# A change to a kernel

A Trainium2 kernel in raw Bass. Each change is traced through the code before it is run; then its result is given, and at the end why.

## The inputs

From the reference program:

~~~python
kernel_name = 'mk_flamingo_gated_d2_seqx_r8_5a30d8'
~~~

The reference program's inputs, by name, type and shape:

~~~text
x: float32 [4, 256, 256]
ctx_2048: float32 [4, 256, 256]
g_xattn: float32 [2]
g_ffn: float32 [2]
L0_xattn_Wq: float32 [256, 256]
L0_xattn_bq: float32 [256]
L0_xattn_Wkv: float32 [256, 512]
L0_xattn_bkv: float32 [512]
L0_xattn_Wp: float32 [256, 256]
L0_xattn_bp: float32 [256]
L0_ffn_router_weight: float32 [32, 256]
L0_ffn_e_bias: float32 [32]
L0_ffn_Wg: float32 [32, 176, 256]
L0_ffn_Wu: float32 [32, 176, 256]
L0_ffn_Wd: float32 [32, 256, 176]
L0_ffn_sWg: float32 [352, 256]
L0_ffn_sWu: float32 [352, 256]
L0_ffn_sWd: float32 [256, 352]
L1_ffn_gate_w: float32 [256, 32]
L1_ffn_wg: float32 [32, 256, 96]
L1_ffn_wu: float32 [32, 256, 96]
L1_ffn_wd: float32 [32, 96, 256]
L1_ffn_sg: float32 [256, 192]
L1_ffn_su: float32 [256, 192]
L1_ffn_sd: float32 [192, 256]
~~~

## The kernel

This version passes the check below. Parts that the changes do not touch are left out, as marked.

~~~python
from contextlib import ExitStack
import concourse.bass as bass
from concourse import mybir
F32 = mybir.dt.float32
F16 = mybir.dt.float16
BF16 = mybir.dt.bfloat16
I32 = mybir.dt.int32
U32 = mybir.dt.uint32
ALU = mybir.AluOpType
ACT = mybir.ActivationFunctionType
AX = mybir.AxisListType
P = 128
T = 1024
NT = T // P
D = 256
KD = D // P
BANK = 512
NH = T // BANK
HEADS0, HD0 = 16, 16
# ... lines 20 to 22 left out
assert PAIRS * HD0 == P and set(zip(Q_PARTS, K_PARTS)) == {(i, j) for i in range(3) for j in range(3)} - {(2, 2)}
# ... lines 24 to 28 left out
TH = NT // 2
# ... lines 30 to 50 left out
        self.engine, self.done, self.count = engine, done, 0
# ... lines 52 to 55 left out
def build(nc, a):
    ctx = ExitStack()
    with ctx:
# ... lines 59 to 62 left out
        psum = ctx.enter_context(nc.psum_tensor("psum", [P, 8, BANK], F32))
        def bank(b, n=1):
            return psum[:, b:b + n, :].rearrange("p b n -> p (b n)")
# ... lines 66 to 73 left out
        oT = sb("oT", [P, KD, T])
        wp = sb("wp", [P, KD, D])
# ... lines 76 to 86 left out
        osb_v = sb("osb_v", [P, 2 * TH * D])
        osb = osb_v[:, 0:TH * D].rearrange("p (t d) -> p t d", t=TH)
        v16 = osb_v[:, TH * D:].bitcast(F16).rearrange("p (t d) -> p t d", t=NT)
        a1pT = (oT[:, :, :].rearrange("p k t -> p (k t)").rearrange("p (j k m) -> p j k m", j=PER_TILE, k=2),
# ... lines 91 to 129 left out
        both = sb("both", [P, IDX, 2, EXPERTS])
# ... lines 131 to 138 left out
        before = sb("before", [P, P])
        ones = sb("ones", [P, P])
# ... lines 141 to 149 left out
        at = {"k": 0, "q": 0}
# ... lines 151 to 158 left out
        k_rows = in_stack("q", NT * HEADS0 * K_SLOTS * HD0, BF16).rearrange("p (x r d) -> p x r d", r=K_SLOTS, d=HD0)
# ... lines 160 to 174 left out
        q_rows = sb("q_rows", [P, NT * HEADS0, PAIRS, HD0], BF16, attention0)
        attention0.close()
        W = sb("W", [P, 44 * 2 * D])
        dn = [v[0:88, i * 2 * D:(i + 1) * 2 * D].rearrange("p (c n) -> p c n", c=2)
              for v in (oT[:, :, :].rearrange("p k t -> p (k t)"), osb_v[:, :]) for i in range(XS_RING // 2)]
# ... lines 180 to 198 left out
        ld = {n: sem("ld_" + n) for n in ("x", "ctxT", "ctok", "wkv", "wq", "wp", "rw", "b", "g")}
# ... lines 200 to 231 left out
        def over_dims(v):
            return v.unsqueeze(2).to_broadcast([P, NT * HEADS0, HD0])
        def q_turned(t, first, n):
            return qstack[:, t // TH, first:first + n, t % TH * P:(t % TH + 1) * P]
        def stack_out(copy, i):
            ps = bank16(4 + i % 4, BF16)
            if i < HEADS0:
                return copy(kstack[:, i, :], ps)
            return copy(q_turned(0, (i - HEADS0) * 8, 8), ps.rearrange("p (h n) -> p h n", h=8))
        def q_tile_turned(pe, ps, t, first, n):
            for i in range(n):
                last = pe.transpose(ps[:, i * P:(i + 1) * P],
                                    q_rows[:, t * HEADS0 + first + i, :, :].rearrange("p r d -> p (r d)"), identb[:, :])
            return last
        with nc.Block() as block:
            @block.sync
            def _(sp):
# ... lines 249 to 260 left out
                sp.dma_start(wp[:, :, :], a["Wp"].rearrange("(k p) n -> p k n", p=P)).then_inc(ld["wp"], 16)
# ... lines 262 to 267 left out
            def _(pool):
# ... lines 269 to 291 left out
                pool.memset(ones[:, :], 1.0)
# ... lines 293 to 303 left out
                pool.affine_select(out=before[:, :], in_=ones[:, :], compare_op=ALU.is_gt, fill=0.0, base=0,
                                   pattern=[[1, P]], channel_multiplier=-1)
            @block.scalar
            def _(act):
# ... lines 308 to 335 left out
                def stacks(first, last):
                    for i in range(first, last):
# ... lines 338 to 348 left out
            def _(dve):
# ... lines 350 to 354 left out
                def evacuate(u, banks, ps, sb_, bias_b):
                    dve.wait_ge(ps, u + 1)
# ... lines 357 to 371 left out
                def repeat(rows, slots, src, part=slice(0, NT * HEADS0)):
                    n, m = part.stop - part.start, len(slots)
                    return dve.tensor_copy(rows[:, part, slots.start:slots.stop, :],
                                           rows[:, part, src:src + 1, :].to_broadcast([P, n, m, HD0]))
# ... lines 376 to 397 left out
                def stacks(first, last):
                    for i in range(first, last):
# ... lines 400 to 402 left out
                quantize(HD0 ** -0.5)
                stacks(0, 10)
                rest(q_rows, 2)
                first, others = slice(0, HEADS0), slice(HEADS0, NT * HEADS0)
                repeat(q_rows, range(1, 3), 0, first)
# ... lines 408 to 412 left out
                repeat(q_rows, range(4, 6), 3, first)
                dve.wait_ge(c1["low"], 2)
                repeat(q_rows, range(7, 8), 6, first).then_inc(c1["rows"], 1)
# ... lines 416 to 422 left out
            def _(pe):
                def project_tokens(act_T, w, ps, banks, turned=None):
                    for u in range(NT // 2):
# ... lines 426 to 432 left out
                        last.then_inc(ps, 1)
# ... lines 434 to 456 left out
                def stack(i):
# ... lines 458 to 460 left out
                    if i < HEADS0:
                        flat = k_rows.rearrange("p (t h) r d -> p t h (r d)", h=HEADS0)
                        for t in range(NT):
                            at_ = slice(t * P, (t + 1) * P)
                            for side in range(2):
                                last = pe.transpose(into[side * P // 2:(side + 1) * P // 2, at_],
                                                    flat[:, t, i, side * HD0:side * HD0 + P // 2], identb[:, :])
# ... lines 468 to 478 left out
                pe.wait_ge(c1["q_sb"], NT // 2)
                for c in range(KD):
                    for t in range(NT):
                        last = pe.transpose(bank16(2 + c, BF16)[:, t * P:(t + 1) * P],
                                            viT[:, c, t * P:(t + 1) * P], identb[:, :])
                    last.then_inc(c1["vt_ps"], 1)
                for i in range(8, HEADS0):
                    stack(i)
                pe.wait_ge(c1["v16"], KD)
                pe.wait_ge(c1["rows"], 2)
                for i in range(HEADS0, STACKS):
                    stack(i)
        UNITS, TILES = (176, 96), (44, 24)
        PART_ROWS, PARTS = (88, 96), (2, 1)
        SHARED = (3, 2)
        SUMMED_ON_PE = (1, 4, 7)
        GATE_SCALE = (2.5, 1.0)
# ... lines 496 to 502 stand in the diff
            for t in range(NT):
                units += [(layer, "shared", t, part) for part in range(SHARED[layer])]
            units += [(layer, "routed", b, 0) for b in range(BLOCKS[layer])]
        FIRST = (0, NT * SHARED[0] + BLOCKS[0])
        LAST = (FIRST[1], len(units))
        def routed(q):
            return units[q][1] == "routed"
        def block_no(q):
            layer, _, b, _ = units[q]
            return layer * BLOCKS[0] + b
        def unit_of_block(n):
            layer = n >= BLOCKS[0]
            return FIRST[layer] + NT * SHARED[layer] + n - layer * BLOCKS[0]
        def ends(q):
            layer, kind, _, part = units[q]
            return kind == "routed" or part == SHARED[layer] - 1
        def item(q):
# ... lines 520 to 546 left out
        c2 = {n: sem("c2_" + n) for n in ("max", "scores", "exp", "p16", "out_ps", "rden", "osb", "q_ps", "q")}
# ... lines 548 to 550 left out
        cp = {n: sem("cp_" + n) for n in (
            "o_ps", "o_sb", "y_ps", "x", "x_ps", "x_sb", "route_ps", "route_sb", "mask", "rank_ps", "ranked", "placed",
            "rep", "rep_ps", "tab")}
        scattered = [sem(f"scattered{i}") for i in range(2)]
        cw = {n: sem("cw_" + n) for n in ("shared", "gu1", "down1")}
        gu0 = [sem(f"cw_gu0_{i}") for i in range(2)]
        xs_in = [sem(f"xs_in{i}") for i in range(XS_RING)]
        dn_in = [sem(f"dn_in{i}") for i in range(XS_RING)]
        y_out = [sem(f"y_out{i}") for i in range(Y_RING)]
        y_in = [sem(f"y_in{i}") for i in range(NT)]
        cf = {n: sem("cf_" + n) for n in (
            "xT_ps", "xT_sb", "g_ps", "s", "h", "hT_ps", "hT_sb", "down", "y_ps", "y_sb", "x_sh", "idx", "half", "pe_sum", "sum")}
        cx = {n: sem("cx_" + n) for n in (
            "scores", "bias", "exp", "rs", "pT_ps", "pT_a", "pT_d", "out_ps", "inv", "out", "x")}
        stored = sem("stored")
        def pT_landed(s):
            return pT_in[s % PT_RING], 16 * (s // PT_RING + 1)
        def y2_landed(layer, t):
            return y_in[t], 16 * (layer + 1)
        def rows_of(layer, t):
# ... lines 571 to 576 stand in the diff
            return slice(t * P, (t + 1) * P)
        with nc.Block() as block:
            @block.sync
            def _(sp):
                def turn(s):
                    sp.wait_ge(c2["p16"], s + 1)
                    if s >= PT_RING:
                        sp.wait_ge(c2["out_ps"], s - PT_RING + 1)
                    sp.dma_start_transpose(pT[:, s % PT_RING, :, :], p16[:, s % P_RING, :]).then_inc(pT_in[s % PT_RING], 16)
                def tiles_in(layer, first, n, done):
                    src = wffn[layer][SHARED[layer] + first:SHARED[layer] + first + n, :, 0:2 * D]
                    at = slice(first * 2 * D, (first + n) * 2 * D)
                    sp.dma_start(W[:, at].rearrange("p (j n) -> p j n", j=n), src.rearrange("j p n -> p j n")).then_inc(done, 16)
                def shared_in(layer):
                    n = SHARED[layer]
                    sp.dma_start(sw[:, 0:n, :], wffn[layer][0:n].rearrange("j p n -> p j n")).then_inc(cw["shared"], 16)
                def table_of(layer, b):
                    n = min(IDX, BLOCKS[layer] - b)
# ... lines 595 to 628 left out
                    sp.dma_start(rows_of(layer, t)[:, 0:k * D], src).then_inc(y_in[t], 16)
                def layer_out(layer):
                    for slot in range(Y_RING):
                        sp.wait_ge(y_out[slot], all_scattered(layer, slot))
                loaded = 0
                for s in range(STEPS):
                    turn(s)
                    if s in SHARED_AT:
                        sp.wait_ge(c2["q_ps"], SHARED_AFTER)
                        part = SHARED_AT.index(s)
                        sp.dma_start(sw[:, part, :], wffn[0][part]).then_inc(cw["shared"], 16)
                    if s in W_AT:
                        sp.wait_ge(c2["scores"], STEPS // 2)
                        tiles_in(0, 16 + W_AT.index(s), 1, gu0[0])
                sp.wait_ge(c2["scores"], STEPS)
                for first in (0, 4, 8, 12, 24, 28, 32, 36, 40):
                    if first == 32:
                        sp.wait_ge(c2["out_ps"], STEPS)
# ... lines 647 to 653 stand in the diff
                    sums_in(0, t)
                shared_in(1)
                for first in range(0, TILES[1], 4):
                    tiles_in(1, first, 4, cw["gu1"])
                sp.wait_ge(cx["pT_ps"], 2 * PAIRS1)
                sp.wait_ge(cf["sum"], NT)
                down1 = wffn[1][SHARED[1]:, :, 2 * D:].rearrange("j (e r) n -> j r e n", r=ROWS)
                for r in range(ROWS):
                    sp.dma_start(dn1[r * TILES[1]:(r + 1) * TILES[1], :, :], down1[:, r, :, :]).then_inc(cw["down1"], 16)
                blocks_in(1)
                layer_out(1)
                o = a["out"].rearrange("(n p) d -> p n d", p=P)
                for t in range(NT):
                    sums_in(1, t)
                for u in range(NT // 2):
                    sp.wait_ge(cf["sum"], NT + 2 * u + 2)
                    sp.dma_start(o[:, UNIT[u], :], x[:, UNIT[u], :]).then_inc(stored, 16)
                sp.wait_ge(stored, 16 * (NT // 2))
            @block.tensor
            def _(pe):
                def scores(s):
                    t, head = step_at(s)
                    if t and head % 8 == 0:
                        pe.wait_ge(c2["q"], 2 * t - 1 + head // 8)
                    if s >= S_RING:
                        pe.wait_ge(c2["exp"], s - S_RING + 1)
                    for n in range(NH):
                        last = pe.matmul(bank(s_bank(s) + n), qstack[:, t // TH, head, t % TH * P:(t % TH + 1) * P],
                                         kstack[:, head, n * BANK:(n + 1) * BANK], start=True, stop=True)
# ... lines 683 to 692 stand in the diff
                        last = pe.matmul(out, unlift[:, :], v, start=False, stop=k == NT - 1)
                    last.then_inc(c2["out_ps"], 1)
                def q_transposed(j):
                    pe.wait_ge(c2["q"], j)
                    if j >= 10:
                        pe.wait_ge(cp["ranked"], j // 2 - 4)
                    q_tile_turned(pe, bank16(1, BF16), 1 + j // 2, j % 2 * 8, 8).then_inc(c2["q_ps"], 1)
                def o_transposed(u):
                    pe.wait_ge(c2["osb"], 2 * u + 2)
                    if u < 3:
                        pe.wait_ge(c2["q"], 10 + 2 * u)
                    if u == NT // 2 - 1:
                        pe.wait_ge(c2["exp"], STEPS)
                    elif u > 0:
                        pe.wait_ge(cp["ranked"], u)
                    ps = bank(post_bank(0, u))
                    for k in range(KD):
                        for i in range(2):
# ... lines 711 to 723 stand in the diff
                    if layer == 1:
                        pe.wait_ge(cp["ranked"], turn_no(1, u) - 1)
                    ps = bank(post_bank(layer, u))
                    for k in range(KD):
                        for i in range(2):
# ... lines 729 to 751 stand in the diff
                        pe.wait_ge(cx["pT_a"], PAIRS1)
                    nb = BLOCKS[layer]
                    for i in range(4):
                        last = pe.matmul(bank(7)[:, i * P:i * P + nb], rep[:, i, :], ident[:, 0:nb], start=True, stop=True)
                    last.then_inc(cp["rep_ps"], 1)
                def x_block_transposed(q):
                    layer, _, b, _ = units[q]
                    n = block_no(q)
                    slot = b % XS_RING
                    pe.wait_ge(xs_in[slot], 16 * ring_turn(layer, b, XS_RING))
                    if b == 0:
                        pe.wait_ge(cp["tab"], layer + 1)
                    if n >= 2:
                        pe.wait_ge(cf["xT_sb"], n - 1)
                    ps = bank((7, 0)[n % 2])
                    for k in range(KD):
                        last = pe.transpose(ps[:, k * P:(k + 1) * P], xs[:, slot, k * P:(k + 1) * P], ident[:, :])
                    last.then_inc(cf["xT_ps"], 1)
# ... lines 770 to 775 left out
                def gate_up(q):
# ... lines 777 to 781 left out
                    if kind == "shared":
                        pe.wait_ge(cw["shared"], 16 * (SHARED[0] + layer))
                        pe.wait_ge(cp["x_sb"], turn_no(layer, index // 2))
                        for k in range(KD):
                            last = pe.matmul(out, xT[:, k, tile_cols(index)], sw[:, part, k * D:(k + 1) * D],
# ... lines 787 to 801 left out
                def h_transposed(q):
# ... lines 803 to 805 left out
                    _, rows, parts = unit_shape(q)
                    for c in range(parts):
                        last = pe.transpose(bank(4)[0:rows, c * P:(c + 1) * P], h[:, q % 2, c * rows:(c + 1) * rows], ident[:, :])
                    last.then_inc(cf["hT_ps"], 1)
                def down(q):
# ... lines 811 to 815 left out
                    _, rows, parts = unit_shape(q)
# ... lines 817 to 819 left out
                    for c in range(parts):
# ... lines 821 to 826 left out
                        last = pe.matmul(out, hT[0:rows, q % 2, c * P:(c + 1) * P], w, start=part == 0 and c == 0,
                                         stop=ends(q) and c == parts - 1)
                    last.then_inc(cf["down"], 1)
                def ffn(layer, i):
                    first, end = FIRST[layer], LAST[layer]
                    q = first + i
# ... lines 833 to 838 left out
                    if first <= q - 1 < end:
                        h_transposed(q - 1)
                    if first <= q - 2 < end:
# ... lines 842 to 878 left out
                                             ctxT[:, k, t * P + j * HD1:t * P + (j + 1) * HD1],
                                             a1pT[t % 2][:, j, k, :], start=k == 0, stop=k == 1, skip_group_check=True)
                    pe.wait_ge(cx["rs"], 2 * t + 2)
                    for m in range(2):
                        for j in range(PER_TILE):
                            at = j % 2 * 2 + m
                            inverse = a1rs[:, (2 * t + j // 2) % A1_RING, at:at + 1]
                            last = pe.matmul(bank(0)[j * HD1:(j + 1) * HD1, D + m * P:D + (m + 1) * P],
                                             inverse.to_broadcast([P, HD1]), ident[:, :], start=True, stop=True,
                                             skip_group_check=True)
                    last.then_inc(cx["out_ps"], 1)
                of_block = {}
                for s in range(S_RING):
                    scores(s)
                for s in range(STEPS + LAG):
                    if s + S_RING < STEPS:
                        scores(s + S_RING)
                    w, at = divmod(s, 2 * HEADS0)
# ... lines 897 to 910 stand in the diff
                        attend(s - LAG)
                    if s == STEPS:
                        pe.wait_ge(c2["exp"], STEPS)
                    if s in (STEPS, STEPS + 1):
                        ffn(0, s - STEPS)
                for i in range(2, LAST[0] - FIRST[0] + 2):
# ... lines 917 to 923 stand in the diff
                        route(0, 3)
                    elif i == 9:
                        rank(0, 3)
                    elif i == 12:
                        spread(0)
                    ffn(0, i)
                for i in range(2 * NT + 7):
                    u, at = divmod(i - 8, 4)
                    if i < 2 * NT:
                        scores1(i)
                    if 2 <= i < 2 * NT + 2:
                        turn1(i - 2, 0)
                        turn1(i - 2, 1)
                    if 4 <= i < 2 * NT + 4 and i % 2 == 0:
                        attend1((i - 4) // 2)
                    if at == 0 and 0 <= u < NT // 2:
                        x_transposed(1, u)
                    elif at == 1 and 0 <= u < NT // 2:
                        route(1, u)
# ... lines 943 to 947 left out
                    if at == 2 and 0 <= u < NT // 2:
                        rank(1, u)
# ... lines 950 to 960 left out
            def _(act):
                def exp(s):
                    t, head = step_at(s)
                    act.wait_ge(c2["max"], s + 1)
                    if s >= 2:
                        act.wait_ge(c2["p16"], s - 1)
                    act.activation(e[:, s % 2, :], bank(s_bank(s), 2), ACT.Exp, bias=nmax[:, s % S_RING:s % S_RING + 1],
                                   accum_out=esum[:, t, head:head + 1]).then_inc(c2["exp"], 1)
                def o_out(u):
                    act.wait_ge(cp["o_ps"], u + 1)
                    for k in range(KD):
                        last = act.activation(oT[:, k, pair_cols(u)], bank(post_bank(0, u))[:, k * D:(k + 1) * D],
# ... lines 973 to 978 left out
                def route_out(layer, u):
                    act.wait_ge(cp["route_ps"], turn_no(layer, u))
# ... lines 981 to 1005 left out
                def ffn(layer, i):
                    first, end = FIRST[layer], LAST[layer]
                    q = first + i
# ... lines 1009 to 1014 left out
                    if first <= q - 2 < end and routed(q - 2):
# ... lines 1016 to 1021 left out
                    for u in range(2):
                        for m in range(2):
                            at = 2 * u + m
                            last = act.activation(a1p[:, n % A1_RING, u, m, :], bank(2 + 2 * (n % 2) + u)[:, m * D:(m + 1) * D],
                                                  ACT.Exp, bias=a1nb[:, n % A1_RING, at:at + 1],
                                                  accum_out=a1sum[:, n % A1_RING, at:at + 1])
                    last.then_inc(cx["exp"], 1)
                def inverse_out1(t):
                    act.wait_ge(cx["out_ps"], t + 1)
                    act.activation(inv1[:, :], bank(0)[:, D:2 * D], ACT.Copy, scale=tgate[:, 1:2]).then_inc(cx["inv"], 1)
                def turned1(n):
                    t = n // 2
                    act.wait_ge(cx["pT_ps"], 2 * n + 2)
                    if t >= 2:
                        act.wait_ge(cx["out_ps"], t - 1)
                    act.activation(a1pT[t % 2][:, n % 2 * 2 + 1, :, :], bank(7).rearrange("p (k m) -> p k m", k=2),
                                   ACT.Copy).then_inc(cx["pT_a"], 1)
                for s in range(STEPS):
# ... lines 1040 to 1052 stand in the diff
                        o_out(3)
                    elif i == 6:
                        norm_apply(act, 6, 3, cn[0]["rstd"], cn[0]["xn"])
                    elif i == 7:
                        x_out(0, 3)
                    elif i == 8:
                        route_out(0, 3)
                    ffn(0, i)
                norm_apply(act, 0, 0, cn[1]["rstd"], cn[1]["xn"], 1)
                norm_apply(act, 1, 1, cn[1]["rstd"], cn[1]["xn"], 1)
                for i in range(2 * NT + 6):
                    u, at = divmod(i - 8, 4)
                    if at == 0 and 0 <= u < NT // 2:
                        norm_apply(act, 2 * u, u, cn[2]["rstd"], cn[2]["xn"])
                    elif at == 1 and 0 <= u < NT // 2:
                        x_out(1, u)
                    if i == 2 * NT + 5:
                        ffn(1, 3)
# ... lines 1071 to 1081 left out
                    if 2 <= i < 2 * NT + 2:
                        turned1(i - 2)
                for i in range(4, LAST[1] - FIRST[1] + 2):
                    ffn(1, i)
            @block.vector
            def _(dve):
                step = Chain(dve, chain["dve"])
                def row_max(s):
                    dve.wait_ge(c2["scores"], s + 1)
                    if s >= S_RING:
                        dve.wait_ge(c2["exp"], s - S_RING + 1)
                    dve.tensor_reduce(nmax[:, s % S_RING:s % S_RING + 1], bank(s_bank(s), 2), AX.X,
                                      ALU.max, negate=True).then_inc(c2["max"], 1)
                def inverse_sum(t):
                    dve.wait_ge(c2["exp"], (t + 1) * HEADS0)
                    dve.reciprocal(rden[:, t, :], esum[:, t, :]).then_inc(c2["rden"], 1)
                def heads(v):
                    return v.rearrange("p (h d) -> p h d", h=HEADS0)
# ... lines 1100 to 1110 stand in the diff
                    norm_stats(dve, step, 2 * u, cn[0]["stats"])
                def over_tokens(v, n):
                    return v.unsqueeze(1).to_broadcast([P, n, EXPERTS])
                def pick_first(values, found, n):
                    for t in range(n):
                        last = dve.max(found[:, t, :], values[:, t, :])
                    step(last)
                def pick_marked(values, found, marked, n):
                    for t in range(n):
                        last = dve.match_replace(marked[:, t, :], found[:, t, :], values[:, t, :], -BIG)
                    step(last)
                def choose0(part, u):
                    sc, sf, ch = score[:, :, :], sfc[:, :, :], chosen[:, :, :]
                    if part == 0:
                        dve.wait_ge(cp["route_sb"], turn_no(0, u))
                        step(dve.tensor_scalar(sc, sc, 0.5, 0.5, ALU.mult, ALU.add))
                        if u == 0:
                            dve.memset(gpad[:, :, GROUPS:], BIG)
                        step(dve.tensor_tensor(sf, sc, over_tokens(eb_b[:, :], 2), ALU.add))
                    elif part == 1:
                        four = sf.rearrange("p t (g i) -> p (t g) i", g=GROUPS)
                        two_of = pairs[:, :, :, :].rearrange("p t g i -> p (t g) i")
                        dve.tensor_tensor(two_of[:, :, 0:3], four[:, :, 0:3], four[:, :, 1:4], ALU.add)
                        dve.tensor_tensor(two_of[:, :, 3:5], four[:, :, 0:2], four[:, :, 2:4], ALU.add)
                        step(dve.tensor_tensor(two_of[:, :, 5:6], four[:, :, 0:1], four[:, :, 3:4], ALU.add))
                    elif part == 2:
                        step(dve.tensor_reduce(gpad[:, :, 0:GROUPS], pairs[:, :, :, :], AX.X, ALU.max))
                        pick_first(gpad, top8, 2)
                    elif part == 3:
                        pick_marked(gpad, top8, gout, 2)
                        step(dve.tensor_tensor(gmask[:, :, :], gout[:, :, 0:GROUPS], gpad[:, :, 0:GROUPS], ALU.not_equal))
                    elif part == 4:
                        step(dve.tensor_tensor(ch.rearrange("p t (g i) -> p (t g) i", g=GROUPS),
                                               sf.rearrange("p t (g i) -> p (t g) i", g=GROUPS),
                                               gmask[:, :, :].rearrange("p t g -> p (t g)").unsqueeze(2)
                                               .to_broadcast([P, 2 * GROUPS, 4]), ALU.mult))
                        pick_first(chosen, top8, 2)
                    elif part == 5:
                        pick_marked(chosen, top8, sfc, 2)
                        dve.tensor_tensor(mask[:, UNIT[u], :], sf, ch, ALU.not_equal).then_inc(cp["mask"], 1)
# ... lines 1151 to 1159 left out
                def place(part, layer, u):
                    k = TOP[layer]
                    here = UNIT[u]
                    flat = "p t e -> p (t e)"
                    if part == 0:
                        dve.wait_ge(cp["mask"], turn_no(layer, u))
                        dve.tensor_tensor_scan(kx[:, :, :].rearrange(flat), restart[:, :, :].rearrange(flat),
                                               mask[:, here, :].rearrange(flat), 0.0, ALU.mult, ALU.add)
                        sc = masked[:, :, 0:EXPERTS] if layer else score[:, :, :]
                        step(dve.tensor_tensor(wgt[:, :, :], mask[:, here, :], sc, ALU.mult))
                        dve.tensor_tensor(xaug[:, here, D:D + EXPERTS], kx[:, :, :],
                                          token_row[:, layer, here].unsqueeze(2).to_broadcast([P, 2, EXPERTS]), ALU.add)
                        step(dve.tensor_reduce(den[:, :], wgt[:, :, :], AX.X, ALU.add))
                    elif part == 1:
                        step(dve.tensor_scalar(den[:, :], den[:, :], 1e-20, None, ALU.add))
                        step(dve.reciprocal(den[:, :], den[:, :]))
                        step(dve.tensor_scalar(den[:, :], den[:, :], tgate[:, 2 + layer:3 + layer], GATE_SCALE[layer],
                                               ALU.mult, ALU.mult))
                        dve.tensor_tensor(xaug[:, here, D + EXPERTS:], wgt[:, :, :],
                                          den[:, :].unsqueeze(2).to_broadcast([P, 2, EXPERTS]), ALU.mult)
                    elif part == 2:
                        dve.wait_ge(cp["rank_ps"], turn_no(layer, u))
                        ps = bank(post_bank(layer, u))
                        step(dve.scalar_tensor_tensor(pos[:, :, :], ps[:, 0:2 * EXPERTS].rearrange("p (t e) -> p t e", t=2), 1.0,
                                                      over_tokens(base[:, u % 2, :], 2), ALU.add, ALU.add))
                        dve.tensor_tensor(base[:, 1 - u % 2, :], base[:, u % 2, :], ps[:, 2 * EXPERTS:3 * EXPERTS],
                                          ALU.add).then_inc(cp["ranked"], 1)
                        step(dve.tensor_tensor(pos[:, :, :], pos[:, :, :], mask[:, here, :], ALU.mult))
                    else:
                        pick_first(pos, posf, 2)
                        dve.tensor_scalar(posi[:, here, 0:k], posf[:, :, 0:k], 1.0, None, ALU.subtract).then_inc(cp["placed"], 1)
                def tables(part, layer):
                    nb = BLOCKS[layer]
                    if part == 0:
# ... lines 1194 to 1198 left out
                        step(dve.tensor_tensor_scan(endb[:, :], ones[:, 0:EXPERTS], nblk[:, :], 0.0, ALU.mult, ALU.add))
# ... lines 1200 to 1204 left out
                        step(dve.scalar_tensor_tensor(junk[:, 1, :], endb[:, :], row_no[:, :], ones[:, 0:EXPERTS], ALU.is_le,
# ... lines 1206 to 1217 left out
                    else:
                        dve.wait_ge(cp["rep_ps"], layer + 1)
                        ps = bank(7)
                        dve.tensor_copy(tab[0:1, 0, 0:nb], ps[0:1, 3 * P:3 * P + nb])
                        dve.tensor_scalar(tab[0:1, 1, 0:nb], ps[0:1, 0:nb], EXPERTS - 1.0, None, ALU.min)
                        dve.tensor_copy(block_expert[:, 0:nb], ps[:, 0:nb])
# ... lines 1224 to 1226 left out
                        step(dve.tensor_scalar(low[:, 0:nb], ps[:, P:P + nb], row_no[:, :], None, ALU.is_le))
                        dve.scalar_tensor_tensor(filled[:, 0:nb], ps[:, 2 * P:2 * P + nb], row_no[:, :], low[:, 0:nb],
# ... lines 1229 to 1244 left out
                def hidden_turned(q):
                    _, rows, parts = unit_shape(q)
# ... lines 1247 to 1249 left out
                    dve.tensor_copy(hT[0:rows, q % 2, 0:parts * P], bank(4)[0:rows, 0:parts * P]).then_inc(cf["hT_sb"], 1)
# ... lines 1251 to 1277 left out
                def ffn(layer, i):
                    first, end = FIRST[layer], LAST[layer]
                    q = first + i
                    if first <= q - 1 < end:
# ... lines 1282 to 1284 left out
                    if first <= q - 2 < end and not routed(q - 2) and ends(q - 2):
# ... lines 1286 to 1333 left out
                        dve.wait_ge(cx["out_ps"], t - 1)
                    dve.tensor_copy(a1pT[t % 2][:, n % 2 * 2, :, :], bank(6).rearrange("p (k m) -> p k m", k=2)).then_inc(cx["pT_d"], 1)
                def tile_out1(t):
                    dve.wait_ge(cx["inv"], t + 1)
                    dve.tensor_tensor(out1[:, :], bank(0)[:, 0:D], inv1[:, :], ALU.mult).then_inc(cx["out"], 1)
                    dve.wait_ge(cx["out"], t + 1)
                    dve.tensor_tensor(x[:, t, :], x[:, t, :], out1[:, :], ALU.add).then_inc(cx["x"], 1)
                    if t % 2 == 1:
                        dve.wait_ge(cx["x"], t + 1)
                        norm_stats(dve, step, t - 1, cn[2]["stats"])
                def q_out(j):
                    dve.wait_ge(c2["q_ps"], j + 1)
                    dve.tensor_copy(q_turned(1 + j // 2, j % 2 * 8, 8),
                                    bank16(1, BF16).rearrange("p (h n) -> p h n", h=8)).then_inc(c2["q"], 1)
                for s in range(STEPS):
                    row_max(s)
                    if s - 3 in TURN_AT:
                        q_out(TURN_AT.index(s - 3))
# ... lines 1352 to 1369 stand in the diff
                        tile_out(NT - 1)
                    elif i == 4:
                        post_x(3)
                    elif i == 8:
                        for part in range(6):
                            choose0(part, 3)
                        place(0, 0, 3)
                        place(1, 0, 3)
                    elif i == 9:
                        place(2, 0, 3)
                        place(3, 0, 3)
                    elif i == 10:
                        tables(0, 0)
                    elif i == 13:
                        tables(1, 0)
                    ffn(0, i)
                for t in range(2):
                    routed_sum(0, t)
                    sums_normed(t, 1)
                for i in range(2 * NT + 8):
# ... lines 1390 to 1392 left out
                    elif at == 1 and 0 <= u < 2:
                        place(2, 1, u)
                        place(3, 1, u)
# ... lines 1396 to 1403 left out
                    if at == 1 and 2 <= u < NT // 2:
                        place(2, 1, u)
                        place(3, 1, u)
# ... lines 1407 to 1415 left out
                    if at == 0 and 0 <= u < NT // 2:
                        place(0, 1, u)
                        place(1, 1, u)
# ... lines 1419 to 1427 left out
            def _(pool):
                step = Chain(pool, chain["pool"])
                def quantize(s):
                    pool.wait_ge(c2["exp"], s + 1)
                    if s >= P_RING:
                        pool.wait_ge(*pT_landed(s - P_RING))
                    pool.tensor_scalar(p16[:, s % P_RING, :], e[:, s % 2, :], PMAX, LIFT, ALU.mult,
                                       ALU.add).then_inc(c2["p16"], 1)
# ... lines 1436 to 1445 left out
                        xs_dram[layer][:, :], bass.IndirectOffsetOnAxis(posi[:, t, k:k + 1], 0), xaug[:, t, :],
                        None).then_inc(scattered[layer], 16)
                def y_scatter(layer, b):
                    n = layer * BLOCKS[0] + b
                    pool.wait_ge(cf["y_sb"], n + 1)
                    pool.wait_ge(cf["idx"], n + 1)
                    slot = b % XS_RING
                    pool.indirect_dma_start(
                        y_dram[layer][:, :], bass.IndirectOffsetOnAxis(idxi[:, slot:slot + 1], 0), ybuf[:, b % Y_RING, :],
                        None).then_inc(y_out[b % Y_RING], 16)
                def half_sum(layer, t):
                    n = TOP[layer] // 2 * D
                    y = rows_of(layer, t)
                    pool.wait_ge(*y2_landed(layer, t))
                    step(pool.tensor_tensor(y[:, 0:n], y[:, 0:n], y[:, n:2 * n], ALU.add))
                    n //= 2
                    pool.tensor_tensor(y[:, 0:n], y[:, 0:n], y[:, n:2 * n], ALU.add).then_inc(cf["half"], 1)
                sent = 0
# ... lines 1464 to 1479 stand in the diff
                        pool.wait_ge(cf["s"], j - 37)
                    elif j == 50:
                        pool.wait_ge(cp["rep"], 1)
                    elif 51 <= j < 62:
                        pool.wait_ge(cf["s"], j - 38)
                    scatter(0, j)
                for b in range(BLOCKS[0]):
                    y_scatter(0, b)
                def rstd1(t, n, turn):
                    norm_rstd(pool, step, t, turn, cn[1]["stats"], cn[1]["rstd"], 1.0 / SCALE1 ** 2, n)
                def rstd2(u):
                    norm_rstd(pool, step, 2 * u, u, cn[2]["stats"], cn[2]["rstd"])
                rstd1(0, 1, 0)
                rstd1(1, 1, 1)
                for t in range(2, 5):
                    half_sum(0, t)
                rstd1(2, 2, 2)
# ... lines 1497 to 1585 left out
~~~

## The check

Each version is built for the chip and then run in the instruction-level simulator with its race detector on. The run must end, and the outputs must be finite and agree with the reference within bounds. A version can fail by a data race, a semaphore race, a deadlock, NaN or inf, wrong values, a read of memory that it has not written, or a refusal by the build. The simulator fills memory that was never written with NaN and refuses most reads of bytes that still belong to an earlier tile.

## Change 1, to the kernel above

~~~diff
--- before.py
+++ after.py
@@ -496,7 +496,7 @@
         STEPS = HEADS0 * NT
         SHARED_AT, SHARED_AFTER = (48, 52, 56), 4
         W_AT = range(70, 102, 4)
-        TURN_AT = [*range(2, 32, 3), 61, 64, 93, 96]
+        TURN_AT = [*range(2, 32, 3), 63, 66, 95, 98]
         wffn = (a["wffn0"], a["wffn1"])
         units = []
         for layer in range(2):
@@ -571,6 +571,8 @@
             return y2_last[t] if layer else y2[t % Y2_RING]
         def all_scattered(layer, slot):
             return 16 * (len(range(slot, BLOCKS[0], Y_RING)) + layer * len(range(slot, BLOCKS[1], Y_RING)))
+        def o_half(t):
+            return bank(0)[:, t % 2 * D:(t % 2 + 1) * D]
         def pair_cols(u):
             return slice(2 * u * P, (2 * u + 2) * P)
         def tile_cols(t):
@@ -647,7 +649,7 @@
                     sp.wait_ge(gu0[loaded % 2], 16 * ((loaded % 2 == 0) * len(W_AT) + loaded // 2))
                     tiles_in(0, first, 4, gu0[loaded % 2])
                     loaded += 1
-                sp.wait_ge(cp["y_ps"], NT // 2)
+                sp.wait_ge(cp["y_ps"], NT)
                 blocks_in(0)
                 layer_out(0)
                 for t in range(NT):
@@ -683,10 +685,10 @@
                     last.then_inc(c2["scores"], 1)
                 def attend(s):
                     t, head = step_at(s)
-                    if head == 0 and t >= 1:
-                        pe.wait_ge(c2["osb"], t)
+                    if head == 0 and t >= 2:
+                        pe.wait_ge(c2["osb"], t - 1)
                     pe.wait_ge(*pT_landed(s))
-                    out = bank(0)[:, head * HD0:(head + 1) * HD0]
+                    out = o_half(t)[:, head * HD0:(head + 1) * HD0]
                     for k in range(NT):
                         v = v16[:, k, head * HD0:(head + 1) * HD0]
                         pe.matmul(out, pT[:, s % PT_RING, k, :], v, start=k == 0, stop=False)
@@ -711,13 +713,12 @@
                             last = pe.transpose(ps[:, k * D + i * P:k * D + (i + 1) * P],
                                                 osb[:, (2 * u + i) % TH, k * P:(k + 1) * P], ident[:, :])
                     last.then_inc(cp["o_ps"], 1)
-                def project(u):
+                def project(u, i):
                     pe.wait_ge(cp["o_sb"], u + 1)
                     ps = bank(post_bank(0, u))
-                    for i in range(2):
-                        for k in range(KD):
-                            last = pe.matmul(ps[:, i * D:(i + 1) * D], oT[:, k, tile_cols(2 * u + i)], wp[:, k, :],
-                                             start=k == 0, stop=k == KD - 1)
+                    for k in range(KD):
+                        last = pe.matmul(ps[:, i * D:(i + 1) * D], oT[:, k, tile_cols(2 * u + i)], wp[:, k, :],
+                                         start=k == 0, stop=k == KD - 1)
                     last.then_inc(cp["y_ps"], 1)
                 def x_transposed(layer, u):
                     pe.wait_ge(cn[2 * layer]["xn"], 2 * u + 2)
@@ -729,23 +730,26 @@
                             last = pe.transpose(ps[:, k * D + i * P:k * D + (i + 1) * P], xn[:, 2 * u + i, k * P:(k + 1) * P],
                                                 ident[:, :])
                     last.then_inc(cp["x_ps"], 1)
-                def route(layer, u):
+                def route(layer, u, tiles=(0, 1)):
                     pe.wait_ge(cp["x_sb"], turn_no(layer, u))
                     ps = bank(post_bank(layer, u))
-                    for i in range(2):
+                    for i in tiles:
                         for k in range(KD):
                             last = pe.matmul(ps[:, i * EXPERTS:(i + 1) * EXPERTS], xT[:, k, tile_cols(2 * u + i)],
                                              rw[:, layer, k, :], start=k == 0, stop=k == KD - 1)
-                    last.then_inc(cp["route_ps"], 1)
-                def rank(layer, u):
+                    if 1 in tiles:
+                        last.then_inc(cp["route_ps"], 1)
+                def rank(layer, u, parts=(0, 1)):
                     pe.wait_ge(cp["mask"], turn_no(layer, u))
                     first, second = mask[:, 2 * u, :], mask[:, 2 * u + 1, :]
                     one, two, total = [bank(post_bank(layer, u))[:, i * EXPERTS:(i + 1) * EXPERTS] for i in range(3)]
-                    pe.matmul(one, before[:, :], first, start=True, stop=True)
-                    pe.matmul(two, before[:, :], second, start=True, stop=False)
-                    pe.matmul(two, ones[:, :], first, start=False, stop=True)
-                    pe.matmul(total, ones[:, :], first, start=True, stop=False)
-                    pe.matmul(total, ones[:, :], second, start=False, stop=True).then_inc(cp["rank_ps"], 1)
+                    if 0 in parts:
+                        pe.matmul(one, before[:, :], first, start=True, stop=True)
+                        pe.matmul(two, before[:, :], second, start=True, stop=False)
+                        pe.matmul(two, ones[:, :], first, start=False, stop=True)
+                    if 1 in parts:
+                        pe.matmul(total, ones[:, :], first, start=True, stop=False)
+                        pe.matmul(total, ones[:, :], second, start=False, stop=True).then_inc(cp["rank_ps"], 1)
                 def spread(layer):
                     pe.wait_ge(cp["rep"], layer + 1)
                     if layer == 1:
@@ -897,14 +901,14 @@
                     if 1 <= w <= 3:
                         if at == 5:
                             o_transposed(w - 1)
-                        elif at == 7:
-                            project(w - 1)
-                        elif at == 11:
+                        elif 7 <= at < 9:
+                            project(w - 1, at - 7)
+                        elif at == 14:
                             x_transposed(0, w - 1)
-                        elif at == 13:
-                            route(0, w - 1)
-                        elif at == 23:
-                            rank(0, w - 1)
+                        elif 16 <= at < 18:
+                            route(0, w - 1, (at - 16,))
+                        elif 25 <= at < 27:
+                            rank(0, w - 1, (at - 25,))
                     if s in TURN_AT:
                         q_transposed(TURN_AT.index(s))
                     if s >= LAG:
@@ -917,7 +921,8 @@
                     if i == 3:
                         o_transposed(3)
                     elif i == 4:
-                        project(3)
+                        project(3, 0)
+                        project(3, 1)
                     elif i == 7:
                         x_transposed(0, 3)
                     elif i == 8:
@@ -1040,13 +1045,13 @@
                     exp(s)
                     w, at = divmod(s, 2 * HEADS0)
                     if 1 <= w <= 3:
-                        if at == 7:
+                        if at == 6:
                             o_out(w - 1)
-                        elif at == 11:
+                        elif at == 13:
                             norm_apply(act, 2 * w - 2, w - 1, cn[0]["rstd"], cn[0]["xn"])
-                        elif at == 13:
+                        elif at == 15:
                             x_out(0, w - 1)
-                        elif at == 15:
+                        elif at == 18:
                             route_out(0, w - 1)
                 for i in range(LAST[0] - FIRST[0] + 2):
                     if i == 3:
@@ -1100,11 +1105,11 @@
                 def tile_out(t):
                     dve.wait_ge(c2["out_ps"], (t + 1) * HEADS0)
                     dve.wait_ge(c2["rden"], t + 1)
-                    dve.tensor_tensor(heads(osb[:, t % TH, :]), heads(bank(0)[:, 0:D]),
+                    dve.tensor_tensor(heads(osb[:, t % TH, :]), heads(o_half(t)),
                                       rden[:, t, :].unsqueeze(2).to_broadcast([P, HEADS0, HD0]), ALU.mult).then_inc(c2["osb"], 1)
                 def post_x(u):
                     two = slice(2 * u, 2 * u + 2)
-                    dve.wait_ge(cp["y_ps"], u + 1)
+                    dve.wait_ge(cp["y_ps"], 2 * u + 2)
                     dve.scalar_tensor_tensor(x[:, two, :], bank(post_bank(0, u)).rearrange("p (t n) -> p t n", t=2), tgate[:, 0:1],
                                              x[:, two, :], ALU.mult, ALU.add).then_inc(cp["x"], 1)
                     dve.wait_ge(cp["x"], u + 1)
@@ -1352,18 +1357,18 @@
                     t, at = divmod(s, HEADS0)
                     if t and at == 2:
                         inverse_sum(t - 1)
-                    elif t and at == 6:
+                    elif t and at == 5:
                         tile_out(t - 1)
                     w, at = divmod(s, 2 * HEADS0)
                     if 1 <= w <= 3:
-                        if at == 11:
+                        if at == 10:
                             post_x(w - 1)
-                        elif 17 <= at < 23:
-                            choose0(at - 17, w - 1)
-                        elif 23 <= at < 25:
-                            place(at - 23, 0, w - 1)
-                        elif 27 <= at < 29:
-                            place(at - 25, 0, w - 1)
+                        elif 20 <= at < 26:
+                            choose0(at - 20, w - 1)
+                        elif 26 <= at < 28:
+                            place(at - 26, 0, w - 1)
+                        elif 29 <= at < 31:
+                            place(at - 27, 0, w - 1)
                 inverse_sum(NT - 1)
                 for i in range(LAST[0] - FIRST[0] + 2):
                     if i == 2:
@@ -1464,16 +1469,16 @@
                 for s in range(STEPS):
                     quantize(s)
                     w, at = divmod(s, 2 * HEADS0)
-                    if 1 <= w <= 3 and at == 9:
+                    if 1 <= w <= 3 and at == 11:
                         norm_rstd(pool, step, 2 * w - 2, w - 1, cn[0]["stats"], cn[0]["rstd"])
-                    if s >= 61 and s % 2 == 1:
+                    if s >= 63 and s % 2 == 1:
                         scatter(0, sent)
                         sent += 1
                 for j in range(sent, NT * TOP[0]):
                     if j == 41:
                         norm_rstd(pool, step, 6, 3, cn[0]["stats"], cn[0]["rstd"])
-                    elif sent < j < 44:
-                        pool.wait_ge(cf["s"], j - sent - (j > 41))
+                    elif 35 <= j < 44:
+                        pool.wait_ge(cf["s"], j - 34 - (j > 41))
                     elif j == 44:
                         pool.wait_ge(cp["route_sb"], turn_no(0, 3))
                     elif 46 <= j < 50:
~~~

### Trace

**Step 1. The diff, hunk by hunk.**
- `TURN_AT`: the last four q turns move from 61, 64, 93, 96 to 63, 66, 95, 98 (bank 1, `c2["q_ps"]`, `c2["q"]`).
- `o_half(t)`: columns 0–255 or 256–511 of bank 0, by tile parity.
- SP waits `y_ps` at `NT` (8), not 4.
- `attend`: waits `osb` at `t - 1` from t=2, and writes `o_half(t)`.
- `project(u, i)`: one tile per call, one `y_ps` increment each.
- `route` and `rank` are split over two steps each.
- The PE, ACT, DVE and Pool step numbers are re-timed; `tile_out` moves from 6 to 5 and reads `o_half(t)`.
- `post_x` waits `2 * u + 2`.
- Pool scatters start at s=63; the tail condition becomes `35 <= j < 44`.

**Step 2. Do the `y_ps` counts still match?** Each `project(u, i)` increments once, so pair u ends at 2u+2, which `post_x` waits for: 2, 4, 6, 8. The last pair calls `project(3, 0)` and `project(3, 1)`, giving 8, which is SP's `NT`. The second call's `start` clears bank bits only after the first group has closed, and the first group's data stays. Counts agree.

**Step 3. Does splitting `route` and `rank` lose an increment?** `route(0, w - 1, (0,))` increments nothing and `(1,)` increments `route_ps` once. `rank` part 1 holds the only `rank_ps` increment. The default tuples keep both parts for the calls at u=3 and in layer 1. PE completes matmuls in program order, so the later increment covers the earlier part. DVE enters `place(2, ...)` only after `rank_ps`. Closed by those increments.

**Step 4. Do the new step numbers form a cycle?** Take w=1.
- DVE runs `tile_out(1)` at 37; PE `o_transposed(0)` at 37; ACT `o_out` at 38; PE `project` at 39 and 40; DVE `post_x` at 42.
- Pool `norm_rstd` runs at 43, ACT `norm_apply` at 45, PE `x_transposed` at 46, ACT `x_out` at 47, PE `route` at 48 and 49, ACT `route_out` at 50.
- DVE `choose0` runs at 52–57, PE `rank` at 57 and 58, and `place` at 58, 59, 61, 62.

PE at 57 waits on the mask made in DVE's step 57. DVE's `row_max(57)` needs only `scores(57)`, which PE issued S_RING steps before. Each chain moves forward; no cycle is seen.

**Step 5. Do the moved q turns fit?** j=10 at PE step 63 waits `ranked` 1, made by DVE at 61. j=11 runs at 66, and `q_out(11)` at DVE step 69, before `tile_out(3)` in that same step. `o_transposed(1)` at PE step 69 wants `q` 12, given by that `q_out`, and the copy needs only PE's step 66. For u=2, `q_out(13)` at DVE step 101 gives 14 to PE's step 101. `scores(112)` and `scores(120)` come at steps 112−S_RING and 120−S_RING with matching `q` waits. It fits.

**Step 6. Does the scatter count hold?** Odd s from 63 to 127 gives 33 scatters, so `sent` is 33, formerly 34. The old tail condition `sent < j` began at 35 and waited `j - sent` = 1; the new one begins at 35 and waits `j - 34` = 1. Pair 0 is placed at DVE step 62, before Pool's 63. The `placed` wait inside `scatter` is left out, so its exact value is not judged.

**Step 7. Is `o_half` safe by bytes?** `attend` of t=2 writes columns 0–255 after `osb` ≥ 1, so after `tile_out(0)` has read them. t=3 waits `osb` ≥ 2 for columns 256–511. Head groups on PE are serial, so each head's `start` clears bits of finished groups only. The byte overlap is closed by `pe.wait_ge(c2["osb"], t - 1)`.

**Step 8. Is `o_half` safe by bank?** Both halves are 256 fp32 columns of the one 2 KiB bank 0, on all 128 partitions. On its PSUM page, the Trainium skill states that a TensorE write and a VectorE read in the same bank and quadrant collide even at disjoint columns, and that the hardware does not arbitrate. So `tile_out(t-1)` on DVE must be ordered against `attend` of tile t on PE. The old line `pe.wait_ge(c2["osb"], t)` did that; the new one waits one tile less. For t=1 there is no `osb` wait at all.

**Step 9. Could another chain order them?** The definition of `LAG` is left out, but the printed code bounds it. `o_transposed(w - 1)` at PE step 32w+5 precedes that step's `attend` and waits `osb` 2w. That needs `attend(32w-1)`, issued at step 32w−1+LAG, so it must be at most 32w+4. Hence LAG ≤ 5, otherwise the passing kernel would hang.

Take t=1. `tile_out(0)` is issued on DVE at s=21 after `row_max(21)`, and waits `out_ps` 16. PE issues `attend(16)` at step 16+LAG ≤ 21. Before it, `scores(16+LAG+S_RING)` waits `exp` count 17+LAG, at most 22. That means `exp(21)`, which needs `row_max(21)`, issued before `tile_out(0)`. So that chain gives no order.

The other wait is `pT_landed(16)`, fed by `p16` 17 and `exp(16)`, hence `row_max(16)`: earlier still. The q turns at PE steps 17 and 20 wait for `q` 5 and 6 from `q_out`, at DVE steps 17 and 20 at the latest, also before `tile_out(0)`. Nothing orders the read.

**Step 10. Other trips.** For t=2, `o_transposed(0)` at PE step 37 waits `osb` 2, which covers `attend(32)` only if LAG is exactly 5. For t=3, `attend(48)` at step 48+LAG waits `osb` 2, while `tile_out(2)` supplies 3 at DVE step 53. Again PE may write columns 256–511 while DVE reads 0–255. t=5 and t=7 repeat it. Just after `attend(15)` completes, DVE becomes free to start its read and PE is free to start `attend(16)` once its transposed block has landed, so real overlap is likely.

**Step 11. Weighing.** The counts, step order and byte reuse hold up. The single fault is that half-bank double buffering removed the order between PE writes and DVE reads of bank 0. It is unordered on every odd t; whether cycles meet depends on when `pT` lands and how far DVE lags. The forecast is a PSUM bank conflict, first possible at `attend(16)` against `tile_out(0)`. The remaining doubt is whether the detector judges bank 0 by bank or by bytes.

Verdict before the run: it fails with a data race (chance of passing: 25 in 100).

### Result

The version failed with a data race.

~~~text
PsumBankConflict: PSUM bank conflict (core 0): PE WRITE(psum) and the earlier DVE READ(psum) both use PSUM bank 0, partitions 0-31, and nothing orders them: the earlier instruction is DVE instruction #90 and engine PE is only synchronized with DVE instructions through #88.
Prior Instruction I-19661 : DVE TensorTensor wait:S[c2_rden]>=1 out=[dt.float32@osb_v_set:[[2048, 128], [1, 256]]] in=[dt.float32@psum_set:[[4096, 128], [1, 256]], dt.float32@rden_set:[[128, 128], [1, 16], [0, 16]]] op=AluOpType.mult  update:S[c2_osb]++1
Current Instruction I-6526 :  PE Matmult wait:S[c2_pT_in0]>=80 out=[dt.float32@psum_set+256:[[4096, 128], [1, 16]]] in=[dt.float16@osb_v_set+2048:[[4096, 128], [1, 16]], dt.float16@pT_set:[[4096, 128], [1, 128]]] start_tensor_calc=True stop_tensor_calc=False tile_size=(128, 128) tile_position=(0, 0) 
~~~

## Trying a fix

Steps 8 and 9 found this: PE's matmul at offset 256, waiting `c2_pT_in0` 80, is `attend(16)`; DVE #90 is `tile_out(0)` reading bank 0, and PE knows DVE only through #88. Both halves share the bank, so `attend` must wait `osb` t from t=1.

~~~diff
--- before.py
+++ after.py
@@ -686,6 +686,6 @@
                 def attend(s):
                     t, head = step_at(s)
-                    if head == 0 and t >= 2:
-                        pe.wait_ge(c2["osb"], t - 1)
+                    if head == 0 and t >= 1:
+                        pe.wait_ge(c2["osb"], t)
                     pe.wait_ge(*pT_landed(s))
                     out = o_half(t)[:, head * HD0:(head + 1) * HD0]
~~~

Count t of `osb` covers `tile_out(t - 1)`, so every write of a new tile follows the last read of bank 0. The risk is a deadlock with the moved turns: `tile_out(3)` follows `q_out(11)`, which needs PE step 66, so `attend(64)` must not come before that step. The old kernel likely had LAG at least 3, which leaves room. Left-out lines could still hide a second fault. Chance of passing: 87 in 100.

The patched version passed the check.

The run confirms that the restored `osb` wait ends the report and that the moved turns do not deadlock; the patched version was not run on a chip. The patch cures the fault and keeps the halves and the new step numbers. It gives up the overlap of one tile's `attend` with the previous `tile_out`, so `o_half` no longer relaxes any order. The forecast's LAG of at least 3 was a guess at left-out lines. The retimed hunks were not tested one by one.

## Why change 1 failed

The deciding rule is on the Trainium skill's PSUM page: accesses of different engines must be ordered per bank and quadrant, disjoint columns included. Before the change, `pe.wait_ge(c2["osb"], t)` under `t >= 1` gave that order for each new tile.

A chip would be harmed whenever the two overlap: the page measures an error status and mostly wrong data for colliding reads.

The trace in hindsight. The forecast was right, by the true cause. Step 8 decided it, by seeing that both halves share bank 0; step 9 then excluded other orderings for the pair reported. `LAG` is left out; step 9 rested on its bound of 5 from printed lines, and `S_RING` cancels. The `placed` wait in step 6 stayed unjudged. The result settles step 11's doubt: the detector judges by bank, since the write begins 256 columns in. The later tiles of step 10 were never reached in the failing version, which stopped at the first conflict. The retimed steps and counts of steps 2 to 6 remain in the patched version, which passed with both halves kept.

To carry over. When a PSUM buffer is doubled so that a wait between two engines' accesses to it can be loosened, check that the two buffers lie in different banks (or quadrants), or that another wait still orders the pair.
